# A change to a kernel

A Trainium2 kernel in raw Bass. Each change is traced through the code before it is run; then its result is given, and at the end why.

## The inputs

From the reference program:

~~~python
kernel_name = 'mk_gnn_preln_d1_gnn_r8_9f6caf'
~~~

The reference program's inputs, by name, type and shape:

~~~text
x: float32 [6250, 64]
src: int32 [200000]
dst: int32 [200000]
edge_attr_16: float32 [200000, 16]
L0_gnn_lin_in_w: float32 [64, 32]
L0_gnn_lin_in_b: float32 [32]
L0_gnn_edge_w1: float32 [3, 16, 32]
L0_gnn_edge_b1: float32 [3, 32]
L0_gnn_edge_w2: float32 [3, 32, 1024]
L0_gnn_edge_b2: float32 [3, 1024]
L0_gnn_root_w: float32 [3, 32, 32]
L0_gnn_root_b: float32 [3, 32]
L0_gnn_lin_out_w: float32 [32, 16]
L0_gnn_lin_out_b: float32 [16]
L0_gnn_dec_w1: float32 [16, 32]
L0_gnn_dec_b1: float32 [32]
L0_gnn_dec_w2: float32 [32, 64]
L0_gnn_dec_b2: float32 [64]
~~~

## The kernel

This version passes the check below. Parts that the changes do not touch are left out, as marked.

~~~python
from contextlib import ExitStack
import concourse.bass as bass
from concourse import mybir
F32 = mybir.dt.float32
BF16 = mybir.dt.bfloat16
I32 = mybir.dt.int32
U32 = mybir.dt.uint32
ALU = mybir.AluOpType
ACT = mybir.ActivationFunctionType
AX = mybir.AxisListType
P = 128
N_NODES = 6250
# ... lines 13 to 15 left out
HID = 32
LAT = 16
LAYERS = 3
EPS = 1e-5
JN = P // HID
GROUPS = -(-N_NODES // JN)
ROWS = -(-GROUPS // P)
# ... lines 23 to 28 stand in the diff
SEGS = 3
CHUNK = SEG * SEGS
CHUNKS = -(-N_EDGES // (P * CHUNK))
TILES = CHUNKS * CHUNK
TROWS = -(-TILES // P)
TPAD = TROWS * P
RING = 3
GRING = SEGS * SUBS
HE_SEGS = CHUNKS * SEGS + 2
WINDOWS = [(0, 9, 2), (9, 18, 3), (18, CHUNKS, 4)]
NGMAX = 4
WMAX = JN * NGMAX
K1 = HID + 1
PARTS = 3
PW = HID // 2
ROW_W = PARTS * PW
FAR = 1 << 20
LCM = 12
PRODUCTS = [(0, 0), (0, 1), (1, 0), (1, 1), (0, 2), (2, 0)]
# ... lines 48 to 53 stand in the diff
    table = nc.dram_tensor("node_table", (GPAD * JN, ROW_W), U32, kind="Internal").ap()
    local_dram = nc.dram_tensor("local_of_edge", (P, TPAD), F32, kind="Internal").ap()
    table_rows = table.rearrange("(c p j) w -> p c (j w)", p=P, j=JN)
    with ExitStack() as ctx:
        def sb(name, shape, dt=F32):
            return ctx.enter_context(nc.sbuf_tensor(name, shape, dt))
        sem_list = []
        def sem(name):
            s = ctx.enter_context(nc.semaphore(name))
            sem_list.append(s)
            return s
# ... lines 65 to 83 stand in the diff
        rootbias = sb("rootbias", [P, 1])
        ea = sb("ea", [SUB * EDGE_F + 1, RING, SUBS, P])
        idx = sb("idx", [P, RING, SEG], U32)
        xg = sb("xg", [P, GRING, SUB, ROW_W], U32)
        eq = sb("eq", [P, SEG, WMAX], I32)
        mask = sb("mask", [P, RING, SEG, WMAX], I32)
        he32 = sb("he32", [P, RING, SEG, HID])
        he_r = sb("he_r", [P, SEG, HID])
        hp = sb("hp", [P, RING, PARTS, SEG, K1], BF16)
        XM_W = PARTS * SUB * WMAX * PW
        work = sb("work", [P, RING * XM_W])
        xm = work[:, :].bitcast(U32).rearrange("p (s w) -> p s w", s=RING)
        mk = sb("mk", [P, K1, CHUNK * NGMAX])
        mk_flat = mk[:, :, :].rearrange("p k u -> p (k u)")
        XW = ROWS * JN * NODE_F
        x_in = work[:, 0:XW]
        x_c = work[:, XW:2 * XW]
        x_s = work[:, 2 * XW:3 * XW]
        x_t = work[:, 3 * XW:4 * XW].rearrange("p (a g) -> p a g", a=2)
        LT_W = TROWS * P
# ... lines 104 to 122 stand in the diff
        s_act = sem("s_act")
        s_pe = sem("s_pe")
        s_pool = sem("s_pool")
        s_store = sem("s_store")
        idx_in = [sem(f"idx_in{i}") for i in range(RING)]
        ea_in = [sem(f"ea_in{i}") for i in range(RING)]
# ... lines 129 to 142 left out
        def stage_end():
            nums = [s.num for s in sem_list]
            assert max(nums) - min(nums) == len(nums) - 1
            nc.gpsimd.dma_reset(range(min(nums), max(nums) + 1))
            nc.gpsimd.sem_clear(range(min(nums), max(nums) + 1))
            nc.all_engine_barrier(sem_only=True)
        with nc.Block() as block:
            @block.sync
            def _(sp):
                sp.dma_start(dst_i, dst_t).then_inc(s_load, 16)
                sp.dma_start(ngt[:, :], tile_ng).then_inc(s_load, 16)
# ... lines 154 to 160 stand in the diff
                sp.wait_ge(s_store, 16)
# ... lines 162 to 168 stand in the diff
                                        base=0, pattern=[[-1, P]], channel_multiplier=1).then_inc(s_pool, 1)
                pool.wait_ge(s_pool, 3)
                nc.gpsimd.memset(msg_t[:, :, :], 0.0)
                nc.gpsimd.memset(hp[:, :, :, :, :], 0.0).then_inc(s_pool, 1)
# ... lines 173 to 185 stand in the diff
                dve.wait_ge(s_dve, 2)
                nc.vector.tensor_tensor(dst_m, dst_m, dst_f, ALU.add).then_inc(s_dve, 1)
                dve.wait_ge(s_dve, 3)
                nc.vector.tensor_reduce(small[:, 0, 0:TROWS], dst_m.rearrange("p (c e) -> p c e", c=TROWS),
                                        axis=AX.X, op=ALU.min)
                nc.vector.tensor_reduce(small[:, 1, 0:TROWS], dst_f.rearrange("p (c e) -> p c e", c=TROWS),
                                        axis=AX.X, op=ALU.max).then_inc(s_dve, 1)
# ... lines 193 to 196 left out
                nc.vector.tensor_copy(hi_i, small[:, 1, 0:TROWS]).then_inc(s_dve, 1)
# ... lines 198 to 201 left out
                nc.vector.tensor_scalar(hi_g, hi_i, 2, None, ALU.arith_shift_right).then_inc(s_dve, 1)
                dve.wait_ge(s_dve, 6)
                nc.vector.tensor_copy(g0_first[:, :], lo_g)
                nc.vector.tensor_copy(small[:, 0, 0:TROWS], hi_g).then_inc(s_dve, 1)
                dve.wait_ge(s_dve, 7)
                nc.vector.tensor_tensor(small[:, 1, 0:TROWS], small[:, 0, 0:TROWS], g0_first[:, :], ALU.subtract)
                nc.vector.tensor_scalar(small[:, 2, 0:TROWS], g0_first[:, :], float(JN), None, ALU.mult)
                nc.vector.drain()
# ... lines 210 to 216 stand in the diff
                                        ALU.subtract).then_inc(s_dve, 1)
                dve.wait_ge(s_pool, 5)
                nc.vector.tensor_copy(iota_g[:, :], iota_i).then_inc(s_dve, 1)
# ... lines 220 to 226 stand in the diff
                s3 = x_s.rearrange("p (n f) -> p n f", f=NODE_F)
                nn = [P, ROWS * JN, NODE_F]
                nc.vector.tensor_reduce(small[:, 0, :], x3, axis=AX.X, op=ALU.add)
                nc.vector.drain()
                nc.vector.tensor_scalar(small[:, 1, :], small[:, 0, :], 1.0 / NODE_F, None, ALU.mult)
                nc.vector.drain()
                nc.vector.tensor_tensor(c3, x3, small[:, 1, :].unsqueeze(2).to_broadcast(nn), ALU.subtract)
                nc.vector.drain()
                nc.vector.tensor_tensor(x_s, x_c, x_c, ALU.mult)
                nc.vector.drain()
                nc.vector.tensor_reduce(small[:, 2, :], s3, axis=AX.X, op=ALU.add)
                nc.vector.drain()
                nc.vector.tensor_scalar(small[:, 3, :], small[:, 2, :], 1.0 / NODE_F, EPS, ALU.mult,
                                        ALU.add).then_inc(s_dve, 1)
                dve.wait_ge(s_act, TROWS + 1)
                nc.vector.reciprocal(small[:, 5, :], small[:, 4, :])
                nc.vector.drain()
                nc.vector.tensor_tensor(s3, c3, small[:, 5, :].unsqueeze(2).to_broadcast(nn), ALU.mult)
                nc.vector.drain()
                nc.vector.tensor_scalar(x_c, x_s, 0.0, None, ALU.max).then_inc(s_dve, 1)
            @block.tensor
            def _(pe):
                pe.wait_ge(s_dve, 9)
                pe.wait_ge(s_pool, 3)
                for c in range(TROWS):
                    if c >= 4:
                        pe.wait_ge(s_act, c - 3)
                    nc.tensor.transpose(ps[:, c % 4, 0:P], loc_t[:, c, :], ident[:, :]).then_inc(s_pe, 1)
                pe.wait_ge(s_dve, 13)
                for a in range(2):
                    for c in range(ROWS):
                        n = a * ROWS + c
                        if n >= 4:
                            pe.wait_ge(s_act, TROWS + 1 + n - 3)
                        nc.tensor.transpose(ps[:, 4 + n % 4, 0:P],
                                            x_c[:, (2 * c + a) * P:(2 * c + a + 1) * P],
                                            ident[:, :]).then_inc(s_pe, 1)
                pe.wait_ge(s_act, TROWS + 1 + 2 * ROWS)
                pe.wait_ge(s_w, 48)
                for b in range(4):
                    w = GPAD // 4
                    for a in range(2):
                        last = nc.tensor.matmul(ps[:, b, 0:w], prew[:, a, :], x_t[:, a, b * w:(b + 1) * w],
                                                start=(a == 0), stop=(a == 1))
                    last.then_inc(s_pe, 1)
            @block.scalar
            def _(act):
                for c in range(TROWS):
                    act.wait_ge(s_pe, c + 1)
                    nc.scalar.copy(local[:, c * P:(c + 1) * P], ps[:, c % 4, 0:P]).then_inc(s_act, 1)
                act.wait_ge(s_dve, 12)
                nc.scalar.activation(small[:, 4, :], small[:, 3, :], ACT.Sqrt).then_inc(s_act, 1)
                for n in range(2 * ROWS):
                    act.wait_ge(s_pe, TROWS + n + 1)
                    nc.scalar.copy(x_t[:, n // ROWS, (n % ROWS) * P:(n % ROWS + 1) * P],
                                   ps[:, 4 + n % 4, 0:P]).then_inc(s_act, 1)
                act.wait_ge(s_w, 48)
                for b in range(4):
                    w = GPAD // 4
                    act.wait_ge(s_pe, TROWS + 2 * ROWS + b + 1)
# ... lines 287 to 351 stand in the diff
        with nc.Fori(0, LAYERS) as layer:
            h_r = work[:, 0:16 * P].rearrange("p (q w) -> p q w", q=4)
            tab = mk_flat[:, 0:ROWS * JN * ROW_W]
            tab_b = tab.bitcast(BF16).rearrange("p (c j s h) -> p c j s h", c=ROWS, j=JN, s=PARTS)
            quads = [(q * 4, min(4, ROWS - q * 4)) for q in range(-(-ROWS // 4))]
            with nc.Block() as block:
                @block.sync
                def _(sp):
                    sp.dma_start(w2[:, :, :].rearrange("p k o -> p (k o)"),
                                 w2_b[bass.ds(layer, 1)].rearrange("a p w -> (a p) w")).then_inc(s_w, 16)
                    sp.dma_start(w1[:, :], w1_b[bass.ds(layer, 1)].rearrange("a p w -> (a p) w")).then_inc(s_w, 16)
                    sp.dma_start(rootw[:, :],
                                 root_b[bass.ds(layer, 1)].rearrange("a p w -> (a p) w")).then_inc(s_w, 16)
                    sp.dma_start(rootbias[:, :],
                                 root_bias[bass.ds(layer, 1)].rearrange("a p w -> (a p) w")).then_inc(s_w, 16)
                    sp.dma_start(local[:, :], local_dram).then_inc(s_w, 16)
                    sp.wait_ge(s_dve, 2 * len(quads) + 1)
                    sp.dma_start(table_rows, tab.bitcast(U32).rearrange("p (c w) -> p c w", c=ROWS)).then_inc(s_store, 16)
                    sp.wait_ge(s_store, 16)
                    sp.wait_ge(s_w, 80)
                @block.tensor
                def _(pe):
                    for c in range(ROWS):
                        last = nc.tensor.transpose(ps[:, c // 4, (c % 4) * P:(c % 4 + 1) * P],
                                                   node_h[:, c * P:(c + 1) * P], ident[:, :])
                        if c % 4 == 3 or c == ROWS - 1:
                            last.then_inc(s_pe, 1)
                @block.scalar
                def _(act):
                    for q, (c0, cn) in enumerate(quads):
                        src = ps[:, q, 0:cn * P].rearrange("p (c j h) -> p c j h", c=cn, j=JN)
                        act.wait_ge(s_pe, q + 1)
                        nc.scalar.copy(tab_b[:, c0:c0 + cn, :, 0, :], src).then_inc(s_act, 1)
                        act.wait_ge(s_dve, 2 * q + 2)
                        rest = h_r[:, q, 0:cn * P].rearrange("p (c j h) -> p c j h", c=cn, j=JN)
                        nc.scalar.copy(tab_b[:, c0:c0 + cn, :, 1, :], rest).then_inc(s_act, 1)
                @block.vector
                def _(dve):
                    nc.vector.memset(agg[:, :], 0.0)
                    nc.vector.tensor_copy(g0[:, :], g0_first[:, :]).then_inc(s_dve, 1)
                    for q, (c0, cn) in enumerate(quads):
                        src = ps[:, q, 0:cn * P].rearrange("p (c j h) -> p c j h", c=cn, j=JN)
                        rest = h_r[:, q, 0:cn * P].rearrange("p (c j h) -> p c j h", c=cn, j=JN)
                        dve.wait_ge(s_act, 2 * q + 1)
                        nc.vector.tensor_tensor(rest, src, tab_b[:, c0:c0 + cn, :, 0, :],
                                                ALU.subtract).then_inc(s_dve, 1)
                        dve.wait_ge(s_act, 2 * q + 2)
                        nc.vector.tensor_tensor(tab_b[:, c0:c0 + cn, :, 2, :], rest,
                                                tab_b[:, c0:c0 + cn, :, 1, :], ALU.subtract).then_inc(s_dve, 1)
            stage_end()
            with nc.Fori(0, n_passes) as _p:
                with nc.Block() as block:
                    @block.sync
                    def _(sp):
                        for n in range(2):
                            sp.dma_start(ea[0:SUB * EDGE_F, n, :, :].rearrange("p a e -> p (a e)"),
                                         ea_t[n]).then_inc(ea_in[n], 16)
                        with sp.Fori(0, CHUNKS) as i:
                            for s in range(SEGS):
                                sp.wait_ge(xm_done, i * (SEGS * SUBS) + (s * SUBS + 3))
                                sp.dma_start(idx[:, s, :],
                                             src_t[bass.ds(i * SEGS + s, 1)].rearrange("a p t -> (a p) t")
                                             ).then_inc(idx_in[s], 16)
                                sp.wait_ge(he_mm, i * SEGS + (s + 1))
                                sp.dma_start(ea[0:SUB * EDGE_F, (s + 2) % RING, :, :].rearrange("p a e -> p (a e)"),
                                             ea_t[bass.ds(i * SEGS + (s + 2), 1)].rearrange("a p w -> (a p) w")
                                             ).then_inc(ea_in[(s + 2) % RING], 16)
                    @block.gpsimd
                    def _(pool):
# ... lines 421 to 443 left out
                    def _(dve):
# ... lines 445 to 451 left out
                        for first, end, ng in WINDOWS:
                            w = JN * ng
                            with dve.Fori(first, end) as i:
                                for s in range(SEGS):
                                    nc.vector.tensor_tensor(
# ... lines 457 to 459 left out
                                        ALU.is_equal).then_inc(mask_eq, 1)
                                    dve.wait_ge(mask_eq, i * SEGS + (s + 1))
                                    nc.vector.tensor_scalar(mask[:, s, :, 0:w], eq[:, :, 0:w], -1, None,
                                                            ALU.mult).then_inc(mask_set, 1)
                                    dve.wait_ge(mask_set, i * SEGS + (s + 1))
                                    for q in range(SUBS):
                                        dve.wait_ge(gathered[s * SUBS + q], i * (SUB * 16) + SUB * 16)
                                        dve.wait_ge(units_done, i * (SEGS * SUBS) + (s * SUBS + q + 1))
                                        for a in range(PARTS):
                                            last = nc.vector.tensor_tensor(
# ... lines 470 to 475 left out
                                        last.then_inc(xm_done, 1)
                                        if q == 0:
                                            dve.wait_ge(he_act, i * SEGS + (s + 2))
                                            he_rest((s + 1) % RING)
                                        elif q == 1:
                                            dve.wait_ge(he_r1, i * SEGS + (s + 2))
                                            he_middle((s + 1) % RING)
# ... lines 483 to 494 stand in the diff
                                                    start=True, stop=True)
                        last.then_inc(he_mm, 1)
                    @block.tensor
                    def _(pe):
                        nc.tensor.sem_inc(units_done, SUBS)
# ... lines 500 to 505 left out
                        for first, end, ng in WINDOWS:
                            with pe.Fori(first, end) as i:
                                for s in range(SEGS):
                                    pe.wait_ge(ea_in[(s + 2) % RING], i * 16 + (16 if s == 0 else 32))
# ... lines 510 to 514 left out
                                    for q in range(SUBS):
# ... lines 516 to 519 left out
                                        for t in range(SUB):
                                            for g in range(ng):
                                                u = (t % 3) * ng + g
                                                for n, (a, b) in enumerate(PRODUCTS):
                                                    last = nc.tensor.matmul(
# ... lines 525 to 527 left out
                                        last.then_inc(units_done, 1)
                                pe.wait_ge(evac, i * (SEGS * SUBS) + (SEGS * SUBS + SUBS))
                                pe.wait_ge(he_act, i * SEGS + (SEGS + 2))
                                for k in range(K1):
                                    last = nc.tensor.matmul(contr[:, 0:CHUNK * ng], w2[:, k, :],
                                                            mk[:, k, 0:CHUNK * ng], start=k == 0, stop=k == K1 - 1)
                                last.then_inc(contr_done, 1)
                    def he_high(slot):
                        he = he_ps[:, :, 0:SUB * HID]
                        nc.scalar.activation(he32[:, slot, :, :].rearrange("p (a t) h -> p a (t h)", a=SUBS), he, ACT.Relu)
                        for a in range(SUBS):
                            last = nc.scalar.activation(hp[:, slot, 0, a * SUB:(a + 1) * SUB, 0:HID],
                                                        he_ps[:, a, 0:SUB * HID].rearrange("p (t h) -> p t h", h=HID),
                                                        ACT.Relu)
                        last.then_inc(he_act, 1)
                    @block.scalar
                    def _(act):
# ... lines 545 to 549 left out
                        for first, end, ng in WINDOWS:
                            with act.Fori(first, end) as i:
                                for s in range(SEGS):
                                    for q in range(SUBS):
# ... lines 554 to 559 left out
                                        nc.scalar.copy(
                                            mk[:, :, n * SUB * ng:(n + 1) * SUB * ng].rearrange(
                                                "p k (b u) -> p b u k", b=2),
                                            ps[:, 2 * q:2 * q + 2, 0:3 * ng * K1].rearrange(
                                                "p b (u k) -> p b u k", k=K1)).then_inc(evac, 1)
                                act.wait_ge(contr_done, i + 1)
                                nc.scalar.copy(msg_t[:, 0:ng, bass.ds(i * CHUNK, CHUNK)],
# ... lines 567 to 619 stand in the diff
                    for b, (g_at, g_n) in enumerate(GBANKS):
                        nc.tensor.matmul(ps[:, b, 0:g_n], rootw[:, :], node_h[:, g_at:g_at + g_n],
# ... lines 622 to 628 stand in the diff
                        nc.vector.tensor_tensor(agg[:, g_at:g_at + g_n], agg[:, g_at:g_at + g_n],
                                                ps[:, b, 0:g_n], ALU.add).then_inc(s_dve, 1)
                @block.scalar
                def _(act):
                    for b, (g_at, g_n) in enumerate(GBANKS):
                        act.wait_ge(s_dve, b + 1)
                        act.wait_ge(s_pe, b + 1)
                        nc.scalar.activation(node_h[:, g_at:g_at + g_n], agg[:, g_at:g_at + g_n], ACT.Relu,
                                             bias=rootbias[:, 0:1])
# ... lines 638 to 647 left out
        with nc.Block() as block:
            @block.sync
            def _(sp):
                sp.dma_start(wout, lout_b).then_inc(s_w, 16)
                sp.dma_start(biases[0:JN * LAT, 1:2], lout_bias).then_inc(s_w, 16)
                sp.dma_start(wdec1[0:JN * LAT, :], dec1_b).then_inc(s_w, 16)
                sp.dma_start(biases[:, 2:3], dec1_bias).then_inc(s_w, 16)
                sp.dma_start(wdec2, dec2_b).then_inc(s_w, 16)
                sp.dma_start(bdec2, dec2_bias).then_inc(s_w, 16)
                sp.dma_start(x_res, x_rows).then_inc(s_load, 16)
                sp.wait_ge(s_dve, ROWS + 1)
                sp.dma_start(out, y).then_inc(s_store, 16)
                sp.wait_ge(s_store, 16)
            @block.tensor
            def _(pe):
                pe.wait_ge(s_w, 96)
# ... lines 664 to 678 left out
            def _(act):
                act.wait_ge(s_w, 96)
                for b in range(4):
                    act.wait_ge(s_pe, b + 1)
                    nc.scalar.activation(z_t[0:JN * LAT, b * FW:(b + 1) * FW], ps[0:JN * LAT, b, 0:FW],
                                         ACT.Identity, bias=biases[0:JN * LAT, 1:2]).then_inc(s_act, 1)
                for b in range(4):
                    act.wait_ge(s_pe, 4 + b + 1)
                    nc.scalar.activation(d_t[:, b * FW:(b + 1) * FW], ps[:, 4 + b, 0:FW], ACT.Relu,
                                         bias=biases[:, 2:3]).then_inc(s_act, 1)
            @block.vector
            def _(dve):
                dve.wait_ge(s_w, 96)
                dve.wait_ge(s_load, 16)
                nc.vector.tensor_tensor(x_res, x_res, bdec2.unsqueeze(1).to_broadcast([P, ROWS, JN * NODE_F]),
                                        ALU.add).then_inc(s_dve, 1)
                dve.wait_ge(s_dve, 1)
                for c in range(ROWS):
                    dve.wait_ge(s_pe, 8 + c + 1)
                    nc.vector.tensor_tensor(y[:, c, :], ps[:, c % 4, 0:JN * NODE_F], x_res[:, c, :],
                                            ALU.add).then_inc(s_dve, 1)
# ... lines 700 to 751 left out
~~~

## The check

Each version is built for the chip and then run in the instruction-level simulator with its race detector on. The run must end, and the outputs must be finite and agree with the reference within bounds. A version can fail by a data race, a semaphore race, a deadlock, NaN or inf, wrong values, a read of memory that it has not written, or a refusal by the build. The simulator fills memory that was never written with NaN and refuses most reads of bytes that still belong to an earlier tile. The race detector takes semaphore waits and drains, with what follows from them, as order. Queue order serves between TensorE's matmuls and transposes, except in the row-tile case below; on another engine it does not order a compute instruction's write after an earlier compute instruction's read, whatever the distance. It also counts as data races, when nothing orders them, two engines on one PSUM bank and 32-partition quadrant, reads included; two matmuls from different row tiles of one tiling mode into one bank and quadrant; and two Pool instructions in which different Q7 cores both read or both write the same 16 partitions, the cores being counted from each operand's start partition. A wait on an engine's compute instruction covers its earlier compute instructions. Most reads of SBUF or PSUM bytes last written under another tensor's name are refused, padding included.

## Change 1, to the kernel above

~~~diff
--- before.py
+++ after.py
@@ -23,6 +23,8 @@
 GPAD = ROWS * P
 GBANK = -(-GROUPS // 4)
 GBANKS = [(b * GBANK, min(GBANK, GROUPS - b * GBANK)) for b in range(4)]
+BAND = 512
+BANDS = -(-GROUPS // BAND)
 SUB = 6
 SUBS = 3
 SEG = SUB * SUBS
@@ -48,6 +50,8 @@
 def groups_of_tile(t):
     c = min(t // CHUNK, CHUNKS - 1)
     return next(ng for a, b, ng in WINDOWS if a <= c < b)
+def groups_of_block(c):
+    return max(groups_of_tile(t) for t in range(c * P, min((c + 1) * P, TILES)))
 def gnn_program(nc, x_rows, src_t, dst_t, ea_t, w1_b, w2_b, root_b, root_bias, lin_w, lin_bias,
                 lout_b, lout_bias, dec1_b, dec1_bias, dec2_b, dec2_bias, tile_ng, tile_valid,
                 tile_scale, out):
@@ -65,19 +69,18 @@
         ps = ctx.enter_context(nc.psum_tensor("ps", [P, 8, 512], F32))
         ident = sb("ident", [P, P])
         node_h = sb("node_h", [P, GPAD])
-        agg = sb("agg", [P, GROUPS])
+        agg = sb("agg", [P, GROUPS - 1 + BANDS * BAND])
         recip = sb("recip", [P, GROUPS])
-        iota_g = sb("iota_g", [P, NGMAX - 1 + GROUPS])
+        iota_g = sb("iota_g", [P, NGMAX - 1 + BAND])
         iota_w = sb("iota_w", [P, WMAX])
         local = sb("local", [P, TPAD])
         g0_first = sb("g0_first", [P, TROWS])
         g0 = sb("g0", [P, TROWS])
-        g0_next = sb("g0_next", [P, TROWS])
         ngt = sb("ngt", [P, TROWS])
-        ngt4 = sb("ngt4", [P, TROWS])
-        passes_i = sb("passes_i", [1, 1], I32)
+        g0_band = sb("g0_band", [P, TROWS])
+        counts_i = sb("counts_i", [P, 2 * TROWS + 2], I32)
         msg_t = sb("msg_t", [P, NGMAX, TPAD])
-        onehot = sb("onehot", [P, 2, NGMAX - 1 + GROUPS + 1], BF16)
+        onehot = sb("onehot", [P, RING, NGMAX + BAND], BF16)
         w2 = sb("w2", [P, K1, P])
         w1 = sb("w1", [SUB * EDGE_F + 1, SUB * HID])
         rootw = sb("rootw", [P, P])
@@ -104,19 +107,20 @@
         loc_t = mk_flat[:, 0:LT_W].rearrange("p (c e) -> p c e", c=TROWS)
         dst_i = mk_flat[:, LT_W:2 * LT_W].bitcast(I32)
         dst_f = mk_flat[:, 2 * LT_W:3 * LT_W]
-        dst_m = work[:, 0:LT_W]
-        cmp = work[:, 0:WMAX * P].rearrange("p (w e) -> p w e", w=WMAX)
-        cnt = work[:, WMAX * P:WMAX * P + TROWS * WMAX].rearrange("p (c w) -> p c w", c=TROWS)
-        cnt_b = work[:, 3400:3400 + WMAX * HID].bitcast(BF16).rearrange("p (d w) -> p d w", d=2)
-        valid = work[:, 3072:3072 + TROWS * WMAX].rearrange("p (c w) -> p c w", c=TROWS)
+        iota_i = mk_flat[:, 3 * LT_W:3 * LT_W + NGMAX - 1 + BAND].bitcast(I32)
+        dst_m = node_h[:, :]
+        into = mk_flat[:, 0:3 * P * WMAX // 2].bitcast(BF16).rearrange("p (d t w) -> p d t w", d=3, w=WMAX)
+        cnt = mk_flat[:, 6000:6000 + TROWS * WMAX].rearrange("p (c w) -> p c w", c=TROWS)
+        valid = mk_flat[:, 6256:6256 + TROWS * WMAX].rearrange("p (c w) -> p c w", c=TROWS)
+        cnt_b = mk_flat[:, 3200:3200 + RING * WMAX * HID // 2].bitcast(BF16).rearrange("p (d w) -> p d w", d=RING)
         he_ps = ps[:, 6:8, :].rearrange("p b c -> p (b c)").rearrange("p (a c) -> p a c", a=4)[:, 0:SUBS, :]
         contr = ps[:, 7, 256:512]
-        r_parts = work[:, 0:2 * PARTS * 256].bitcast(BF16).rearrange("p (d a w) -> p d a w", d=2, a=PARTS)
-        r_rest = work[:, 2 * PARTS * 256:2 * PARTS * 256 + 1024].rearrange("p (d w) -> p d w", d=2)
+        r_parts = work[:, 0:RING * PARTS * 256].bitcast(BF16).rearrange("p (d a w) -> p d a w", d=RING, a=PARTS)
+        r_rest = work[:, RING * PARTS * 256:RING * PARTS * 256 + RING * 512].rearrange("p (d w) -> p d w", d=RING)
         small = sb("small", [P, 8, ROWS * JN])
+        ones = sb("ones", [P, 2], BF16)
         prew = sb("prew", [P, 2, P])
         biases = sb("biases", [P, 4])
-        iota_i = mk_flat[:, 3 * LT_W:3 * LT_W + NGMAX - 1 + GROUPS].bitcast(I32)
         s_load = sem("s_load")
         s_w = sem("s_w")
         s_dve = sem("s_dve")
@@ -154,7 +158,6 @@
                 sp.dma_start(small[:, 7, 0:TROWS], tile_scale).then_inc(s_load, 16)
                 sp.dma_start(prew[:, :, :], lin_w).then_inc(s_w, 16)
                 sp.dma_start(biases[:, 0:1], lin_bias).then_inc(s_w, 16)
-                sp.wait_ge(s_dve, 4)
                 sp.dma_start(x_in.rearrange("p (c w) -> p c w", c=ROWS), x_rows).then_inc(s_w, 16)
                 sp.wait_ge(s_act, TROWS)
                 sp.dma_start(local_dram, local[:, :]).then_inc(s_store, 16)
@@ -162,7 +165,7 @@
             @block.gpsimd
             def _(pool):
                 nc.gpsimd.memset(ident[:, :], 0.0).then_inc(s_pool, 1)
-                nc.gpsimd.iota(iota_i, pattern=[[1, NGMAX - 1 + GROUPS]], base=-(NGMAX - 1),
+                nc.gpsimd.iota(iota_i, pattern=[[1, NGMAX - 1 + BAND]], base=-(NGMAX - 1),
                                channel_multiplier=0).then_inc(s_pool, 1)
                 pool.wait_ge(s_pool, 2)
                 nc.gpsimd.affine_select(out=ident[:, :], in_=ident[:, :], compare_op=ALU.not_equal, fill=1.0,
@@ -173,13 +176,13 @@
                 pool.wait_ge(s_pool, 4)
                 nc.gpsimd.memset(hp[:, :, 0, :, HID:K1], 1.0).then_inc(s_pool, 1)
                 pool.wait_ge(s_dve, 8)
-                nc.gpsimd.partition_all_reduce(small[:, 6, 2:3], small[:, 6, 1:2], P,
+                nc.gpsimd.partition_all_reduce(small[:, 7, 0:2 * TROWS + 1], small[:, 6, 0:2 * TROWS + 1], P,
                                                bass.bass_isa.ReduceOp.max).then_inc(s_pool, 1)
             @block.vector
             def _(dve):
                 nc.vector.memset(ea[SUB * EDGE_F:SUB * EDGE_F + 1, :, :, :], 1.0)
                 dve.wait_ge(s_load, 48)
-                nc.vector.tensor_scalar(ngt4[:, :], ngt[:, :], float(JN), None, ALU.mult)
+                nc.vector.memset(ones[:, :], 1.0)
                 nc.vector.tensor_copy(dst_f, dst_i).then_inc(s_dve, 1)
                 dve.wait_ge(s_dve, 1)
                 nc.vector.tensor_scalar(dst_m, dst_f, 0.0, float(FAR), ALU.is_lt, ALU.mult).then_inc(s_dve, 1)
@@ -210,7 +213,9 @@
                 nc.vector.scalar_tensor_tensor(small[:, 3, 0:TROWS], small[:, 1, 0:TROWS], 1.0,
                                                small[:, 7, 0:TROWS], ALU.add, ALU.mult)
                 nc.vector.drain()
-                nc.vector.tensor_reduce(small[:, 6, 1:2], small[:, 3, 0:TROWS], axis=AX.X,
+                nc.vector.tensor_scalar(small[:, 6, 0:TROWS], g0_first[:, :], -1.0, None, ALU.mult)
+                nc.vector.tensor_copy(small[:, 6, TROWS:2 * TROWS], small[:, 0, 0:TROWS])
+                nc.vector.tensor_reduce(small[:, 6, 2 * TROWS:2 * TROWS + 1], small[:, 3, 0:TROWS], axis=AX.X,
                                         op=ALU.max).then_inc(s_dve, 1)
                 nc.vector.tensor_tensor(loc_t, dst_f.rearrange("p (c e) -> p c e", c=TROWS),
                                         small[:, 2, 0:TROWS].unsqueeze(2).to_broadcast([P, TROWS, P]),
@@ -220,7 +225,22 @@
                 dve.wait_ge(s_dve, 10)
                 nc.vector.tensor_scalar(iota_w[:, :], iota_g[:, NGMAX - 1:NGMAX - 1 + WMAX], 0.0, None, ALU.add)
                 dve.wait_ge(s_pool, 6)
-                nc.vector.tensor_copy(passes_i[0:1, 0:1], small[0:1, 6, 2:3]).then_inc(s_dve, 1)
+                first, last = small[:, 7, 0:TROWS], small[:, 7, TROWS:2 * TROWS]
+                nc.vector.tensor_tensor(g0_first[:, :], g0_first[:, :], first, ALU.add)
+                nc.vector.tensor_tensor(last, last, first, ALU.add)
+                nc.vector.drain()
+                nc.vector.tensor_scalar(counts_i[:, 0:TROWS], first, -1.0, None, ALU.mult)
+                nc.vector.tensor_copy(counts_i[:, TROWS:2 * TROWS + 1], small[:, 7, TROWS:2 * TROWS + 1])
+                nc.vector.drain()
+                nc.vector.tensor_scalar(small[:, 5, 0:TROWS].bitcast(I32), counts_i[:, TROWS:2 * TROWS],
+                                        BAND.bit_length() - 1, None, ALU.arith_shift_right)
+                nc.vector.drain()
+                nc.vector.tensor_copy(small[:, 6, 0:TROWS], small[:, 5, 0:TROWS].bitcast(I32))
+                nc.vector.drain()
+                nc.vector.tensor_reduce(small[:, 6, TROWS:TROWS + 1], small[:, 6, 0:TROWS], axis=AX.X, op=ALU.max)
+                nc.vector.drain()
+                nc.vector.tensor_scalar(counts_i[:, 2 * TROWS + 1:2 * TROWS + 2], small[:, 6, TROWS:TROWS + 1],
+                                        1.0, None, ALU.add).then_inc(s_dve, 1)
                 dve.wait_ge(s_w, 48)
                 x3 = x_in.rearrange("p (n f) -> p n f", f=NODE_F)
                 c3 = x_c.rearrange("p (n f) -> p n f", f=NODE_F)
@@ -287,65 +307,101 @@
                     nc.scalar.activation(node_h[:, b * w:(b + 1) * w], ps[:, b, 0:w], ACT.Relu,
                                          bias=biases[:, 0:1]).then_inc(s_act, 1)
         stage_end()
-        need = nc.values_load(passes_i[0:1, 0:1], min_val=1, max_val=LCM * GROUPS)
+        need = nc.values_load(counts_i[0:1, 2 * TROWS:2 * TROWS + 1], min_val=1, max_val=LCM * GROUPS)
         n_passes = (need + (LCM - 1)) // LCM
-        def group_products(terms, c):
-            for b, (g_at, g_n) in enumerate(GBANKS):
-                for n, (g, sums) in enumerate(terms):
-                    at = NGMAX - 1 - g + g_at
-                    last = nc.tensor.matmul(ps[:, b, 0:g_n], sums, onehot[:, c % 2, at:at + g_n],
-                                            start=c == 0 and n == 0,
-                                            stop=c == TROWS - 1 and n == len(terms) - 1)
+        n_bands = nc.values_load(counts_i[0:1, 2 * TROWS + 1:2 * TROWS + 2], min_val=1, max_val=BANDS)
+        def tile_onehot(c):
+            return nc.vector.tensor_scalar(onehot[:, c % RING, 0:NGMAX - 1 + BAND], iota_g[:, :],
+                                    g0_band[:, c:c + 1], None, ALU.is_equal)
+        def band_products(terms, c):
+            for n, (g, sums) in enumerate(terms):
+                at = NGMAX - 1 - g
+                last = nc.tensor.matmul(ps[:, c % 2, 0:BAND], sums, onehot[:, c % RING, at:at + BAND],
+                                        start=n == 0, stop=n == len(terms) - 1)
             return last
+        def add_band(dve, c, band):
+            at = dve.value_load(counts_i[0:1, c:c + 1], min_val=0, max_val=GROUPS - 1) + band * BAND
+            return nc.vector.tensor_tensor(agg[:, bass.ds(at, BAND)], agg[:, bass.ds(at, BAND)],
+                                           ps[:, c % 2, 0:BAND], ALU.add)
+        def next_windows():
+            nc.vector.tensor_tensor(g0[:, :], g0[:, :], ngt[:, :], ALU.add)
+            for first, end, ng in WINDOWS:
+                nc.vector.tensor_scalar(local[:, first * CHUNK:end * CHUNK], local[:, first * CHUNK:end * CHUNK],
+                                        float(-JN * ng), None, ALU.add)
         with nc.Block() as block:
             @block.sync
             def _(sp):
                 sp.dma_start(valid.rearrange("p c w -> p (c w)"), tile_valid).then_inc(s_load, 16)
+                sp.wait_ge(s_load, 16)
             @block.vector
             def _(dve):
-                nc.vector.memset(recip[:, :], 0.0)
-                nc.vector.tensor_copy(g0[:, :], g0_first[:, :]).then_inc(s_dve, 1)
-                dve.wait_ge(s_load, 16)
+                nc.vector.memset(agg[:, :], 0.0)
+                nc.vector.tensor_copy(g0[:, :], g0_first[:, :])
         stage_end()
         with nc.Fori(0, n_passes) as _p:
             with nc.Block() as block:
                 @block.vector
                 def _(dve):
                     for c in range(TROWS):
-                        nc.vector.tensor_tensor(cmp, loc_t[:, c, :].unsqueeze(1).to_broadcast([P, WMAX, P]),
-                                                iota_w[:, :].unsqueeze(2).to_broadcast([P, WMAX, P]),
-                                                ALU.is_equal)
-                        nc.vector.drain()
-                        nc.vector.tensor_reduce(cnt[:, c, :], cmp, axis=AX.X, op=ALU.add)
-                        nc.vector.drain()
-                    nc.vector.tensor_tensor(cnt, cnt, valid, ALU.mult)
-                    nc.vector.drain()
-                    for c in range(TROWS):
-                        if c >= 2:
-                            dve.wait_ge(s_pe, c - 1)
-                        nc.vector.tensor_copy(cnt_b[:, c % 2, :].rearrange("p (w o) -> p w o", o=HID),
-                                              cnt[:, c, :].unsqueeze(2).to_broadcast([P, WMAX, HID]))
-                        nc.vector.tensor_scalar(onehot[:, c % 2, 0:NGMAX - 1 + GROUPS], iota_g[:, :],
-                                                g0[:, c:c + 1], None, ALU.is_equal).then_inc(s_dve, 1)
-                    nc.vector.drain()
-                    nc.vector.tensor_tensor(g0[:, :], g0[:, :], ngt[:, :], ALU.add)
-                    nc.vector.tensor_tensor(loc_t, loc_t, ngt4[:, :].unsqueeze(2).to_broadcast([P, TROWS, P]),
-                                            ALU.subtract)
+                        if c >= 3:
+                            dve.wait_ge(s_pe, c - 2)
+                        nc.vector.tensor_tensor(into[:, c % 3, :, :],
+                                                local[:, c * P:(c + 1) * P].unsqueeze(2).to_broadcast([P, P, WMAX]),
+                                                iota_w[:, :].unsqueeze(1).to_broadcast([P, P, WMAX]),
+                                                ALU.is_equal).then_inc(s_dve, 1)
                     dve.wait_ge(s_pe, TROWS)
-                    for b, (g_at, g_n) in enumerate(GBANKS):
-                        nc.vector.tensor_tensor(recip[:, g_at:g_at + g_n], recip[:, g_at:g_at + g_n],
-                                                ps[:, b, 0:g_n], ALU.add)
+                    nc.vector.tensor_tensor(cnt.rearrange("p c w -> p (c w)"), ps[:, 0, 0:TROWS * WMAX],
+                                            valid.rearrange("p c w -> p (c w)"), ALU.mult)
+                    nc.vector.tensor_copy(g0_band[:, :], g0[:, :])
                 @block.tensor
                 def _(pe):
                     for c in range(TROWS):
                         pe.wait_ge(s_dve, c + 1)
-                        terms = [(g, cnt_b[:, c % 2, g * P:(g + 1) * P]) for g in range(NGMAX)]
-                        group_products(terms, c).then_inc(s_pe, 1)
+                        for w in range(WMAX):
+                            last = nc.tensor.matmul(ps[:, 0, c * WMAX + w:c * WMAX + w + 1], into[:, c % 3, :, w],
+                                                    ones[:, 0:1], start=True, stop=True)
+                        last.then_inc(s_pe, 1)
+            stage_end()
+            with nc.Fori(0, n_bands) as band:
+                with nc.Block() as block:
+                    @block.scalar
+                    def _(act):
+                        for c in range(TROWS):
+                            if c >= RING:
+                                act.wait_ge(s_pe, c - RING + 1)
+                            nc.scalar.copy(cnt_b[:, c % RING, :].rearrange("p (w o) -> p w o", o=HID),
+                                           cnt[:, c, :].unsqueeze(2).to_broadcast([P, WMAX, HID])).then_inc(s_act, 1)
+                    @block.vector
+                    def _(dve):
+                        for c in range(TROWS):
+                            if c >= RING:
+                                dve.wait_ge(s_pe, c - RING + 1)
+                            tile_onehot(c).then_inc(s_dve, 1)
+                            if c:
+                                dve.wait_ge(s_pe, c)
+                                add_band(dve, c - 1, band).then_inc(s_store, 1)
+                        dve.wait_ge(s_pe, TROWS)
+                        add_band(dve, TROWS - 1, band)
+                        nc.vector.tensor_scalar(g0_band[:, :], g0_band[:, :], float(-BAND), None, ALU.add)
+                    @block.tensor
+                    def _(pe):
+                        for c in range(TROWS):
+                            pe.wait_ge(s_dve, c + 1)
+                            pe.wait_ge(s_act, c + 1)
+                            if c >= 2:
+                                pe.wait_ge(s_store, c - 1)
+                            band_products([(g, cnt_b[:, c % RING, g * P:(g + 1) * P])
+                                           for g in range(groups_of_block(c))], c).then_inc(s_pe, 1)
+                stage_end()
+            with nc.Block() as block:
+                @block.vector
+                def _(dve):
+                    next_windows()
             stage_end()
         with nc.Block() as block:
             @block.vector
             def _(dve):
-                nc.vector.tensor_scalar(recip[:, :], recip[:, :], 1.0, None, ALU.max)
+                nc.vector.tensor_scalar(recip[:, :], agg[:, 0:GROUPS], 1.0, None, ALU.max)
                 nc.vector.drain()
                 nc.vector.reciprocal(recip[:, :], recip[:, :])
         stage_end()
@@ -483,12 +539,9 @@
                                         else:
                                             dve.wait_ge(he_mid, i * SEGS + (s + 2))
                                             he_low((s + 1) % RING)
+                        nc.vector.tensor_copy(g0_band[:, :], g0[:, :])
                         nc.vector.drain()
-                        nc.vector.tensor_tensor(g0_next[:, :], g0[:, :], ngt[:, :], ALU.add)
-                        for first, end, ng in WINDOWS:
-                            nc.vector.tensor_scalar(local[:, first * CHUNK:end * CHUNK],
-                                                    local[:, first * CHUNK:end * CHUNK],
-                                                    float(-JN * ng), None, ALU.add)
+                        next_windows()
                     def he_products(slot):
                         for a in range(SUBS):
                             last = nc.tensor.matmul(he_ps[:, a, 0:SUB * HID], ea[:, slot, a, :], w1[:, :],
@@ -567,53 +620,74 @@
                                                contr[:, 0:CHUNK * ng].rearrange("p (t g) -> p g t", g=ng)
                                                ).then_inc(r_done, 1)
                 stage_end()
-                with nc.Block() as block:
-                    @block.tensor
-                    def _(pe):
-                        def to_rows(c):
-                            if c >= 2:
-                                pe.wait_ge(s_dve, c - 1)
-                            for g in range(NGMAX):
-                                last = nc.tensor.transpose(ps[:, 4 + c % 2, g * P:(g + 1) * P],
-                                                           msg_t[:, g, c * P:(c + 1) * P], ident[:, :])
-                            last.then_inc(s_pe, 1)
-                        to_rows(0)
-                        for c in range(TROWS):
-                            if c + 1 < TROWS:
-                                to_rows(c + 1)
-                            pe.wait_ge(s_dve, c + 1)
-                            terms = [(g, r_parts[:, c % 2, a, g * P:(g + 1) * P])
-                                     for g in range(NGMAX) for a in range(PARTS)]
-                            group_products(terms, c).then_inc(s_pool, 1)
-                    @block.scalar
-                    def _(act):
-                        for c in range(TROWS):
-                            act.wait_ge(s_pe, c + 1)
-                            if c >= 2:
-                                act.wait_ge(s_pool, c - 1)
-                            nc.scalar.copy(r_parts[:, c % 2, 0, :], ps[:, 4 + c % 2, :]).then_inc(s_act, 1)
-                            act.wait_ge(s_load, c + 1)
-                            nc.scalar.copy(r_parts[:, c % 2, 1, :], r_rest[:, c % 2, :]).then_inc(s_act, 1)
-                    @block.vector
-                    def _(dve):
-                        for c in range(TROWS):
-                            if c >= 2:
-                                dve.wait_ge(s_pool, c - 1)
-                            nc.vector.tensor_scalar(onehot[:, c % 2, 0:NGMAX - 1 + GROUPS], iota_g[:, :],
-                                                    g0[:, c:c + 1], None, ALU.is_equal)
-                            dve.wait_ge(s_act, 2 * c + 1)
-                            nc.vector.tensor_tensor(r_rest[:, c % 2, :], ps[:, 4 + c % 2, :],
-                                                    r_parts[:, c % 2, 0, :], ALU.subtract).then_inc(s_load, 1)
-                            dve.wait_ge(s_act, 2 * c + 2)
-                            nc.vector.tensor_tensor(r_parts[:, c % 2, 2, :], r_rest[:, c % 2, :],
-                                                    r_parts[:, c % 2, 1, :], ALU.subtract).then_inc(s_dve, 1)
-                        nc.vector.drain()
-                        nc.vector.tensor_copy(g0[:, :], g0_next[:, :])
-                        dve.wait_ge(s_pool, TROWS)
-                        for b, (g_at, g_n) in enumerate(GBANKS):
-                            nc.vector.tensor_tensor(agg[:, g_at:g_at + g_n], agg[:, g_at:g_at + g_n],
-                                                    ps[:, b, 0:g_n], ALU.add)
-                stage_end()
+                with nc.Fori(0, n_bands) as band:
+                    with nc.Block() as block:
+                        @block.tensor
+                        def _(pe):
+                            def to_rows(c):
+                                if c >= RING:
+                                    pe.wait_ge(s_load, c - RING + 1)
+                                for g in range(groups_of_block(c)):
+                                    last = nc.tensor.transpose(ps[:, 4 + c % RING, g * P:(g + 1) * P],
+                                                               msg_t[:, g, c * P:(c + 1) * P], ident[:, :])
+                                last.then_inc(s_pe, 1)
+                            to_rows(0)
+                            to_rows(1)
+                            for c in range(TROWS):
+                                if c + 2 < TROWS:
+                                    to_rows(c + 2)
+                                pe.wait_ge(s_dve, c + 1)
+                                if c >= 2:
+                                    pe.wait_ge(s_store, c - 1)
+                                band_products([(g, r_parts[:, c % RING, a, g * P:(g + 1) * P])
+                                               for g in range(groups_of_block(c)) for a in range(PARTS)],
+                                              c).then_inc(s_w, 1)
+                        @block.scalar
+                        def _(act):
+                            def high(c):
+                                w = groups_of_block(c) * P
+                                act.wait_ge(s_pe, c + 1)
+                                if c >= RING:
+                                    act.wait_ge(s_w, c - RING + 1)
+                                nc.scalar.copy(r_parts[:, c % RING, 0, 0:w],
+                                               ps[:, 4 + c % RING, 0:w]).then_inc(s_act, 1)
+                            high(0)
+                            for c in range(TROWS):
+                                if c + 1 < TROWS:
+                                    high(c + 1)
+                                w = groups_of_block(c) * P
+                                act.wait_ge(s_load, c + 1)
+                                nc.scalar.copy(r_parts[:, c % RING, 1, 0:w],
+                                               r_rest[:, c % RING, 0:w]).then_inc(s_pool, 1)
+                        @block.vector
+                        def _(dve):
+                            def low(c):
+                                w = groups_of_block(c) * P
+                                dve.wait_ge(s_pool, c + 1)
+                                nc.vector.tensor_tensor(r_parts[:, c % RING, 2, 0:w], r_rest[:, c % RING, 0:w],
+                                                        r_parts[:, c % RING, 1, 0:w],
+                                                        ALU.subtract).then_inc(s_dve, 1)
+                            def add(c):
+                                dve.wait_ge(s_w, c + 1)
+                                add_band(dve, c, band).then_inc(s_store, 1)
+                            for c in range(TROWS):
+                                w = groups_of_block(c) * P
+                                if c >= RING:
+                                    dve.wait_ge(s_w, c - RING + 1)
+                                tile_onehot(c)
+                                dve.wait_ge(s_act, c + 1)
+                                nc.vector.tensor_tensor(r_rest[:, c % RING, 0:w], ps[:, 4 + c % RING, 0:w],
+                                                        r_parts[:, c % RING, 0, 0:w],
+                                                        ALU.subtract).then_inc(s_load, 1)
+                                if c >= 1:
+                                    low(c - 1)
+                                if c >= 2:
+                                    add(c - 2)
+                            low(TROWS - 1)
+                            add(TROWS - 2)
+                            add(TROWS - 1)
+                            nc.vector.tensor_scalar(g0_band[:, :], g0_band[:, :], float(-BAND), None, ALU.add)
+                    stage_end()
             with nc.Block() as block:
                 @block.tensor
                 def _(pe):
@@ -622,7 +696,7 @@
                                          start=True, stop=True).then_inc(s_pe, 1)
                 @block.vector
                 def _(dve):
-                    nc.vector.tensor_tensor(agg[:, :], agg[:, :], recip[:, :], ALU.mult)
+                    nc.vector.tensor_tensor(agg[:, 0:GROUPS], agg[:, 0:GROUPS], recip[:, :], ALU.mult)
                     nc.vector.drain()
                     for b, (g_at, g_n) in enumerate(GBANKS):
                         dve.wait_ge(s_pe, b + 1)
~~~

### Trace

1. Hunks in order.
 - Constants: BAND=512, BANDS=ceil(1563/512)=4; `groups_of_block` added.
 - Buffers: `agg` widened to 1562+2048=3610; `iota_g` cut to 515; `onehot` made [3, 516]; `g0_band`, `counts_i`, `ones` added; `g0_next`, `ngt4`, `passes_i` gone. `dst_m` moves to `node_h`; `into`, `cnt`, `valid`, `cnt_b` move into `mk_flat`; `r_parts`, `r_rest` get 3 slots.
 - Setup: the wait `s_dve, 4` before the `x_in` load goes; the all-reduce widens to 2*TROWS+1 columns; DVE computes block minima, spans and the band count.
 - Count stage: compares go to `into`, matmuls against `ones` into bank 0, then a band loop on banks 0 and 1 with s_dve, s_act, s_pe, s_store.
 - Layer pass: `next_windows` replaces the inline updates; a band loop uses banks 4 to 6 for rows and 0, 1 for sums, with s_pe, s_load, s_act, s_pool, s_dve, s_w, s_store.
 - Tail: `agg[:, 0:GROUPS]`.

2. Sizes. GROUPS=1563, ROWS=13, GPAD=1664. N_EDGES is in left-out lines; `dst_m = node_h[:, :]` against `dst_f` fits only with TROWS=13, which agrees with `iota_i` having fitted in 7128 words of `mk` before. That is taken as the working value, not proven. Then `into` takes words 0 to 3072, `cnt_b` 3200 to 3968, `cnt` 6000 to 6208, `valid` 6256 to 6464: disjoint and inside 7128. `r_rest` ends at 2304+1536=3840 of 13824. SBUF growth: +8188 for `agg`, -4204 for `iota_g`, -3172 for `onehot`, about +60 for the small ones, so under 1 KiB; the total cannot be formed.

3. Setup. Does the early `x_in` load hit live data? `dst_m` no longer lies in `work`, so the removed wait had nothing left to protect. s_dve: the widened reduction still makes 8, `loc_t` 9, `iota_g` 10, the band count 11, so PE's 13 and ACT's 12 hold. The Pool output overwrites `small[:, 7]` (tile scale), read before s_dve 8, which Pool awaits. `g0_first` is updated after `dve.wait_ge(s_pool, 6)`, which follows s_dve 8 and so its earlier reads. All 27 reduced columns are written by the three DVE instructions before s_dve 8. Closed.

4. Index arithmetic. Column j of `onehot` is 1 where j-3 equals g0_band; a read at 3-g gives x = g0_band+g. A tile at 510 with four groups hits 510, 511 in band 0 and, at -2, 0 and 1 in band 1. Span at most 1562 gives 1562>>9+1=4=BANDS. The largest slice ends at 1562+3*512+512=3610, the width of `agg`. In `groups_of_block`, lower-`ng` tiles in a mixed block read `msg_t` rows that Pool's memset zeroed. Values look right.

5. Counting block. DVE writes `into[c % 3]` from c=3 after `wait_ge(s_pe, c - 2)`; at c=3 that is PE's block 0 done. 13*16=208 columns fit bank 0, and each matmul stands alone, so clearing bits over the bank loses nothing (the Trainium skill's PSUM page: bits, not data, are cleared). DVE reads the bank only after s_pe 13. Closed.

6. Count band loop, slots. `cnt_b` and `onehot` slots are reused after s_pe c-2, meaning PE's c-3 is complete. PE at c>=2 waits `s_store, c - 1`, so adds 0 to c-2 have released the bank. DVE reads bank (c-1)%2 while PE writes c%2. Trip 1: DVE makes onehot 1 and waits s_pe 1, for which PE needs only s_dve 1 and s_act 1. No cycle.

7. The same loop, `agg`. `add_band` reads and writes `agg[:, bass.ds(at, BAND)]`. Are two successive adds ordered? DVE's queue is onehot(c), add(c-1), onehot(c+1), add(c). Before add(c) stands `dve.wait_ge(s_pe, c+1)`. PE's product c waited s_dve c+1, which is onehot(c), queued before add(c-1), and s_store c-1, which covers adds 0 to c-2. So add(c-1) is not covered. At c=5: s_pe 6 implies s_dve 6 (onehot 5) and s_store 4 (adds 0 to 3); add 4 is free. DVE never waits on s_store itself and no drain stands in `add_band`.

8. Do the addresses overlap? Each slice is 512 groups wide, and thirteen starting minima lie in 0..1562. If every two neighbouring blocks were disjoint, starts would have to differ by 512 or more at every step. In ascending order, thirteen such starts do not fit; spread evenly they differ by about 120, and unsorted they would all be near 0. Neighbours therefore overlap, with the layout's order being the only unseen factor. Add(c) writes bytes that add(c-1) reads, and reads bytes that it writes. The check states that queue order off TensorE does not order a write after an earlier read at any distance. The Trainium skill's VectorE page also states that the built-in pipeline drain does not make a same-engine read-after-write safe.

9. Could `dve.value_load` between the adds supply the order? It reads `counts_i`, not `agg`, and the printed lines show no drain or semaphore with it. What the builder emits for it is not shown; this is the one thing that could close the suspicion.

10. Layer band loop. The queue at trip c is onehot(c), r_rest(c), low(c-1), add(c-2). Add(c-1) one trip later waits s_w c; that product waited s_dve c, i.e. low(c-1), queued just before add(c-2), and s_store only to add c-3. The s_pool wait reaches back to r_rest(c), also earlier than add(c-2). Same gap. At the tail, `add(TROWS - 2)` and `add(TROWS - 1)` are adjacent; s_w 13 implies low(12) and adds 0 to 10, not add 11.

11. Remaining layer accesses. `r_parts` slots are rewritten after s_w c-2; `r_rest(c)` after the same wait, which follows low(c-3) through s_dve. Banks 4 to 6 are reused after s_load c-2; s_load c+1 is DVE's read, and that read waited s_act, so ACT's read is also covered. `high(c)` and DVE on one bank are separated by s_act. `g0_band` is decremented after waits that cover every onehot. `tensor_copy(g0_band, g0)` is drained before `next_windows` rewrites g0. These close.

12. Weighing. Values, sizes, bank use and progress hold. The first fault met would be in the count band loop: consecutive `add_band` instructions on overlapping `agg` columns with neither wait nor drain covering the previous one, repeated in the layer loop. The forecast is a data race, reserved only for what `value_load` may bring with it.

Verdict before the run: it fails with a data race (chance of passing: 30 in 100).

### Result

The version failed with a data race.

~~~text
RaceCondition: Single-core race (core 0)
READ(agg) without proper synchronization with prior op WRITE(agg) which is DVE instruction #59, but this READ is only synchronized with DVE instructions through #58.
Prior Instruction I-761 : DVE TensorTensor out=[dt.float32@agg_set:R[DVE_tmp_768][[3610, 128], [1, 512]]] in=[dt.float32@agg_set:R[DVE_tmp_768][[3610, 128], [1, 512]], dt.float32@ps_set:[[4096, 128], [1, 512]]] op=AluOpType.add  update:S[s_store]++1
Current Instruction I-781 : DVE TensorTensor out=[dt.float32@agg_set:R[DVE_tmp_786][[3610, 128], [1, 512]]] in=[dt.float32@agg_set:R[DVE_tmp_786][[3610, 128], [1, 512]], dt.float32@ps_set+512:[[4096, 128], [1, 512]]] op=AluOpType.add  update:S[s_store]++1
~~~

## Trying a fix

Step 7 found it: I-781 reads `agg` that I-761, DVE #59, wrote, while its order reaches only #58; both add to overlapping slices. `add_band` must first finish the previous add. A drain there also covers step 10's layer loop and both tails.

~~~diff
--- before.py
+++ after.py
@@ -322,4 +322,5 @@
         def add_band(dve, c, band):
             at = dve.value_load(counts_i[0:1, c:c + 1], min_val=0, max_val=GROUPS - 1) + band * BAND
+            nc.vector.drain()
             return nc.vector.tensor_tensor(agg[:, bass.ds(at, BAND)], agg[:, bass.ds(at, BAND)],
                                            ps[:, c % 2, 0:BAND], ALU.add)
~~~

Every add now follows a drain, so the earlier add's read and write of `agg` are complete before the next starts. The drain waits on DVE alone and increments no semaphore, so it adds no cycle, changes no count and takes no space. The slots and banks of both loops close by their printed waits. The remaining risk is a fault further on, in the layer loop or in the values, that this race hid. Chance of passing: 83 in 100.

The patched version passed the check.

The pass confirms that a drain before each add gives the order the check lacked, with no second fault behind it in this run; the patched version was not run on a chip. The patch cures the fault. It also makes each add wait for DVE work it does not need, such as `tile_onehot(c)` or `low(c - 1)`. The layer loop and the tails were not tested alone.

## Why change 1 failed

The check's rule decides: waits and drains count as order, and DVE queue order does not, here for a read after a write. Before the change, the adds of one pass went to disjoint `GBANKS` slices, and in each pass an `nc.vector.drain()` stood ahead of its adds.

Chip harm is unclear: the Trainium skill's VectorE page measures stale same-engine reads, but says one intervening DVE op removes them. Between the last two adds of each loop the printed lines show only a wait and a `value_load`, whose instructions are not printed.

The trace in hindsight. Step 7 decided it with `add(c-1) is not covered`. Step 8 put the write after an earlier read first; the message reports the read after write that the step named second. Step 2 took TROWS=13 as an inference with the edge count left out. Step 9's doubt is settled: whatever `value_load` emits gave no order that the detector accepts. Step 10's layer gap follows the same pattern, and the patched version closes it through the shared `add_band`. The pass also supports the closures on values, sizes and progress.

To carry over. When a change makes an engine other than TensorE read bytes that it wrote before, or write bytes that it read before, trace the waits and drains ahead of the later instruction and see whether one covers the earlier instruction, or one queued after it, or whether all stop short of it.
